# A change to a kernel

A Trainium2 kernel in raw Bass. Each change is traced through the code before it is run; then its result is given, and at the end why.

## The inputs

The reference program's inputs, by name, type and shape:

~~~text
x: float32 [16, 256, 1024]
ctx_2048: float32 [16, 256, 1024]
L0_attn_w_q: float32 [1024, 1024]
L0_attn_w_k: float32 [1024, 1024]
L0_attn_w_v: float32 [1024, 1024]
L0_attn_w_o: float32 [1024, 1024]
L0_ffn_A: float32 [8, 64, 1024]
L0_ffn_B: float32 [8, 1024, 64]
L0_ffn_Wr: float32 [8, 1024]
L0_ffn_br: float32 [8]
~~~

## The kernel

This version passes the check below. Parts that the changes do not touch are left out, as marked.

~~~python
from contextlib import ExitStack
import numpy as np
import concourse.bass as bass
from concourse import mybir
F32 = mybir.dt.float32
F16 = mybir.dt.float16
BF16 = mybir.dt.bfloat16
ALU = mybir.AluOpType
ACT = mybir.ActivationFunctionType
AX = mybir.AxisListType
P = 128
NB = 16
T = 256
NT = T // P
D = 1024
DT = D // P
H = 16
HD = D // H
NPAIR = H // 2
GROUP = 128
NG = D // GROUP
BANK = 512
NJ = 3
PVW = HD + 2
E = 8
R = 64
ER = E * R
ERT = ER // P
# ... lines 29 to 31 left out
E_SCALE = 64.0
LN_EPS = 1e-5
# ... lines 34 to 44 left out
IDENT_DONE = 4
# ... lines 46 to 52 left out
    rows = [slice(HD * e, HD * e + HD) for e in range(2)]
# ... lines 54 to 67 left out
def exponentials(act, prob, least):
    act.activation(prob[:, 0:P], prob[:, 0:P], ACT.Exp, scale=-1.0, bias=least[:, 0:1])
    return act.activation(prob[:, P:3 * P], prob[:, P:3 * P], ACT.Exp, scale=-1.0,
                          bias=least[:, 1:2])
def weights_times_values(pe, out, pT, v, h):
    for q, blocks in ((0, ((0, 0),)), (1, ((1, 0), (2, 1)))):
        for b, kt in blocks:
            for i, j in ((1, 0), (0, 1), (0, 0)):
                last = pe.matmul(out[:, q, 0:HD + 1], pT(i, b), v[:, j, kt, h, :],
# ... lines 77 to 79 left out
def program(nc, x, ctx, w_q, w_k, w_v, w_o, A, B, Wr, br, rope_cos, rope_sin, out):
    scratch = nc.dram_tensor("after_self_attention", (NB, T, D), F32, kind="Internal").ap()
    queries = nc.dram_tensor("queries", (NB, NT, P, 2 * D), F16, kind="Internal").ap()
    with ExitStack() as st:
        def sb(name, shape, dt=F32):
            return st.enter_context(nc.sbuf_tensor(name, shape, dt))
        ident = sb("ident", [P, P])
        mask = sb("mask", [P, 2 * P])
        ps_j = [st.enter_context(nc.psum_tensor(f"ps_j{k}", [P, BANK], F32)) for k in range(NJ)]
        ps_s = [st.enter_context(nc.psum_tensor(f"ps_s{k}", [P, BANK], F32)) for k in range(2)]
        ps_t = [st.enter_context(nc.psum_tensor(f"ps_t{k}", [P, BANK], F32)) for k in range(2)]
# ... lines 91 to 100 stand in the diff
    ident, mask = consts
    ps_j, ps_s, ps_t, ps_ob = banks
# ... lines 103 to 114 stand in the diff
    raw = sb("raw", [P, 2, 2, T])
    swp = sb("swp", [P, 2, T])
    qk = sb("qk", [P, 2, 2, T], F16)
    prob = sb("prob", [P, 2, 3 * P])
    halves = sb("halves", [P, 2, 2, 3 * P], F16)
# ... lines 120 to 125 left out
    nothing = sb("nothing", [P, 1])
    minus_half = sb("minus_half", [P, 1])
    NS = 4
    asum = sb("asum", [P, NS, NG])
    scaleW = sb("scaleW", [P, NS, NG])
    high = sb("high", [P, NS, NG], F16)
    low = sb("low", [P, NS, NG])
    thr = sb("thr", [P, NS, 2, NG])
    def staging(name, slots, pairs):
        with ExitStack() as tmp:
            return [tmp.enter_context(nc.sbuf_tensor(f"{n}_{name}", shape, dt)) for n, shape, dt in
# ... lines 137 to 145 left out
    x_t = x.rearrange("b (n p) d -> (b n) p d", p=P)
    scr_t = scratch.rearrange("b (n p) d -> (b n) p d", p=P)
    q_t = queries.rearrange("b n p d -> (b n) p d")
    GP = NB * NPAIR
# ... lines 150 to 176 left out
    def staged(n):
        if n < NQKV:
            stage, below, sign, rows = first_set
# ... lines 180 to 188 stand in the diff
    step_of = {c: g for g, c in extra.items()}
    NM = NT * NB
    x_load, q_load, q_store, stats_at, apply_at, split_at = {}, {}, {}, {}, {}, {}
    for m in range(2, NM):
        g, second = NPAIR * (m // 2 - 1), m % 2
        x_load[max(g + 3 if second else g - 2, -1)] = m
        stats_at[g + 4 if second else g - 1] = ("x", m)
        apply_at[g + 5 if second else g] = ("x", m)
        split_at[g + 5 if second else g + 2] = ("x", m)
    for m in range(NM):
# ... lines 199 to 205 stand in the diff
    split = {c: n for n, c in enumerate(splits)}
    def in_xin(c):
        return c[1] != 1 if c[0] == "x" else c[1] in (NM - 3, NM - 1)
    def tile(c):
# ... lines 210 to 216 stand in the diff
        return place[c] + 1
    with st:
        def sem(name):
            return st.enter_context(nc.semaphore(name))
        consts_done = sem("consts_done")
# ... lines 222 to 226 left out
        low_done = sem("low_done")
        compared = sem("compared")
        signs = sem("signs")
# ... lines 230 to 235 stand in the diff
        q2T_in = sem("q2T_in")
        res_in = [sem(f"res_in{k}") for k in range(2)]
        x1_out = [sem(f"x1_out{k}") for k in range(2)]
        q_out = sem("q_out")
        swapped = [sem(f"swapped{p}") for p in range(2)]
        j_ready = sem("j_ready")
# ... lines 242 to 266 left out
        zeroed = sem("zeroed")
        block = st.enter_context(nc.Block())
        def freed(c):
            if c[0] == "qk":
                return raw_done, c[1] + 1
            k = place[c] % NBANK
            return j_free[k], len([o for o in order[k:place[c] + 1:NBANK] if o[0] != "qk"])
# ... lines 274 to 284 left out
                return w_in[n % NS], 16 * (n // NS + 1)
            return wo_in[n % 2], 16 * ((n - NQKV) // 2 + 1)
        def weights_transposed(n):
# ... lines 288 to 295 stand in the diff
                    sp.wait_ge(signs, n - NS + 1)
                if n >= NQKV + 2:
                    sp.wait_ge(signs, n - 1)
                sp.dma_start(staged(n)[0], mats[m][t * P:t * P + P]) \
# ... lines 300 to 313 left out
            def load_x(m):
                sp.wait_ge(x_lo, split[before(("x", m))] + 1)
                sp.dma_start(xin[:], x_t[m]).then_inc(x_in, 16)
# ... lines 317 to 371 left out
            for to, source in ((cos, rope_cos), (sin, rope_sin)):
                sp.dma_start(to[:], source).then_inc(tables_in, 16)
# ... lines 374 to 381 left out
            for g in range(GEND):
# ... lines 383 to 388 left out
                if g % NPAIR == 2 and NPAIR < g < GEND - NPAIR:
                    transpose_y(g // NPAIR - 1)
                if g - 2 in split_at and split_at[g - 2][0] == "q":
                    store_queries(split_at[g - 2][1])
                if g in q_store:
# ... lines 394 to 399 stand in the diff
                    transpose_probabilities(g - SCORES)
                for n in tiles_at(g, 1) + tiles_at(g, 2):
# ... lines 402 to 408 stand in the diff
                if place[c] >= NBANK:
                    pe.wait_ge(*freed(order[place[c] - NBANK]))
                return bank(c)
            def queries_and_keys(g):
                b, s = g // NPAIR, g % NPAIR
                to = claim(("qk", g, 0))
# ... lines 415 to 421 left out
                split_product(pe, to[:, T:2 * T], lambda i, a: wkT[:, i, a, bass.ts(s, P)],
                              lambda i, a: xT[:, b % 2, i, a, :], DT).then_inc(j_ready, 1)
# ... lines 424 to 429 left out
            def weighted_sums(g):
# ... lines 431 to 437 left out
                for e in range(2):
                    last = weights_times_values(pe, ps_o[:, e],
                                                lambda i, k: probT[:, e, i, k], v, 2 * t + e)
                last.then_inc(o_ready, 1)
            def product_of_values(c):
                b, j = c[1], c[2]
                to = claim(c)
# ... lines 445 to 448 left out
                split_product(pe, to[:], lambda i, a: xT[:, b % 2, i, a, bass.ts(j // 2, P)],
                              lambda i, a: wvT[:, i, a, bass.ts(j % 2, BANK)], DT) \
                    .then_inc(j_ready, 1)
            def out_projection(c):
                b, j = c[1], c[2]
                to = claim(c)
                pe.wait_ge(yT_in, 32 * (b + 1))
                if b == 0 and j == 0:
                    pe.wait_ge(*weights_transposed(4 * DT - 1))
# ... lines 458 to 467 stand in the diff
                    weighted_sums(g - SUMS)
                if g in extra and extra[g][0] == "v":
# ... lines 470 to 473 left out
        def _(act):
            def scaled_rows(n):
                sign, rows = staged(n)[2:]
# ... lines 477 to 482 left out
                for i, scale in ((0, scaleW), (1, low)):
                    for g in range(NG):
                        cols = bass.ts(g, GROUP)
# ... lines 486 to 491 stand in the diff
                    act.wait_ge(*transposed(splits[split[c] - 1]))
                act.activation(xh[:, 0], tile(c), ACT.Copy).then_inc(x_hi, 1)
            def high_values(c):
                b, j = c[1], c[2]
                act.wait_ge(j_ready, ready(c))
                if b > 0:
                    act.wait_ge(o_ready, NPAIR * (b - 1) + 4 * (j % 2) + 4)
                act.activation(v[:, 0, j // 2, bass.ts(j % 2, H // 2), 0:HD],
                               bank(c)[:].rearrange("p (h d) -> p h d", d=HD),
                               ACT.Copy, scale=1.0 / W_SCALE).then_inc(v_hi, 1)
            def high_y(g):
# ... lines 503 to 506 left out
                act.activation(yh[:, :, 0, bass.ts(t, P)], y[:, g % 2], ACT.Copy).then_inc(y_hi, 1)
            def projection(g):
                act.wait_ge(j_ready, ready(("qk", g, 0)))
                if g > 1:
                    act.wait_ge(qk_done, g - 1)
                act.activation(raw[:, g % 2].rearrange("p w n -> p (w n)"), bank(("qk", g, 0))[:],
                               ACT.Copy, scale=1.0 / W_SCALE).then_inc(raw_done, 1)
# ... lines 514 to 526 left out
            for g in range(GEND):
# ... lines 528 to 531 left out
                if g < GP:
                    projection(g)
                for n in tiles_at(g, 0):
                    scaled_rows(n)
                if 0 <= g - SCORES < GP:
# ... lines 537 to 542 stand in the diff
                    scaled_rows(n)
        @block.gpsimd
        def _(pool):
            def reciprocal_root(c):
                pool.wait_ge(ln_stat, 4 * norm[c] + 4)
                pool.tensor_tensor(rstd[:], rstd[:], minus_half[:], ALU.pow).then_inc(ln_pow, 1)
            def low_tile(c):
                pool.wait_ge(x_hi, split[c] + 1)
                pool.tensor_tensor(xh[:, 1], tile(c), xh[:, 0], ALU.subtract).then_inc(x_lo, 1)
            def sines(g):
                pool.wait_ge(swapped[g % 2], 64 * (g // 2 + 1))
                pool.tensor_tensor(swp[:], swp[:],
                                   sin[:].unsqueeze(1).broadcast_to([P, 2, T]), ALU.mult) \
                    .then_inc(sin_done, 1)
            def low_y(g):
                pair = bass.ts(g % NPAIR, P)
                pool.wait_ge(y_hi, g + 1)
                pool.tensor_tensor(yh[:, :, 1, pair], y[:, g % 2], yh[:, :, 0, pair],
                                   ALU.subtract).then_inc(y_lo, 1)
            def low_probabilities(g):
                for e in range(2):
                    pool.wait_ge(prob_hi, 2 * g + e + 1)
                    pool.tensor_tensor(halves[:, e, 1, :], prob[:, e],
                                       halves[:, e, 0, :],
                                       ALU.subtract).then_inc(prob_lo, 1)
            make_identity(pool, ident, mask, consts_done)
            pool.memset(minus_half[:], -0.5).then_inc(zeroed, 1)
            pool.memset(v[:, 0, :, :, HD:HD + 1], 1.0).then_inc(zeroed, 1)
            pool.memset(v[:, 1, :, :, HD:HD + 1], 0.0).then_inc(zeroed, 1)
            pool.wait_ge(zeroed, 3)
            for c in norms[0:3]:
                reciprocal_root(c)
                if c in splits[0:2]:
                    low_tile(c)
            pool.wait_ge(tables_in, 32)
            for g in range(GEND):
                if 0 <= g - SCORES < GP:
                    sines(g - SCORES)
                if 0 <= g - SUMS - 1 < GP:
                    low_y(g - SUMS - 1)
                if g in stats_at:
                    reciprocal_root(stats_at[g])
                if 0 <= g - SCORES < GP:
                    low_probabilities(g - SCORES)
                if g in split_at:
                    low_tile(split_at[g])
        @block.vector
        def _(dve):
# ... lines 591 to 617 left out
            def tile_stats(c):
# ... lines 619 to 624 left out
                for j in range(2):
                    if c[0] == "q":
                        dve.wait_ge(*freed(("o", c[1] // 2, 2 * (c[1] % 2) + j)))
                    dve.bn_stats(stats[:, j, :], tile(c)[:, bass.ts(j, BANK)]).then_inc(ln_stat, 1)
                dve.wait_ge(ln_stat, 4 * n + 2)
                dve.memset(nothing[:], 0.0)
                dve.bn_aggr(mv[:], stats[:]).then_inc(ln_stat, 1)
                dve.wait_ge(ln_stat, 4 * n + 3)
                dve.tensor_scalar(rstd[:], mv[:, 1:2], LN_EPS, divisor * divisor, ALU.add,
                                  ALU.mult).then_inc(ln_stat, 1)
            def norm_apply(c):
# ... lines 636 to 638 left out
                dve.tensor_scalar(tile(c), tile(c), mv[:, 0:1], rstd[:],
                                  ALU.subtract, ALU.mult).then_inc(ln_done, 1)
            def low_values(c):
                b, j = c[1], c[2]
                heads = bass.ts(j % 2, H // 2)
                dve.wait_ge(v_hi, values.index(c) + 1)
                dve.scalar_tensor_tensor(
                    v[:, 1, j // 2, heads, 0:HD],
# ... lines 647 to 652 stand in the diff
                dve.wait_ge(j_ready, ready(c))
                dve.wait_ge(*sum_loaded(m))
                dve.scalar_tensor_tensor(z, bank(c)[:], 1.0 / W_SCALE, z, ALU.mult, ALU.add) \
                    .then_inc(freed(c)[0], 1)
# ... lines 657 to 663 left out
            def rotated(g):
# ... lines 665 to 670 left out
                dve.tensor_tensor(z, z, swp[:], ALU.add).then_inc(rot_done, 1)
# ... lines 672 to 696 left out
            dve.wait_ge(consts_done, IDENT_DONE)
            dve.wait_ge(tables_in, 32)
            for g in range(GEND):
# ... lines 700 to 707 left out
                if g in apply_at:
                    norm_apply(apply_at[g])
                if g in stats_at:
                    tile_stats(stats_at[g])
                for n in tiles_at(g, 1):
# ... lines 713 to 726 stand in the diff
    ps_l = ps_ob[:, 2 * NT * PVW:2 * NT * PVW + NT * E].rearrange("p (n e) -> p n e", n=NT)
    st = ExitStack()
    def sb(name, shape, dt=F32):
        return st.enter_context(nc.sbuf_tensor(name, shape, dt))
    def sem(name):
        return st.enter_context(nc.semaphore(name))
    x_t = scratch.rearrange("b (n p) d -> b p n d", p=P)
    q_t = queries.rearrange("b n p d -> b p n d")
    ctx_t = ctx.rearrange("b (n p) d -> b p n d", p=P)
    out_t = out.rearrange("b (n p) d -> b p n d", p=P)
    GP = NB * NPAIR
    SUMS = 3
    FIRST, SECOND = range(DT // 2), range(DT // 2, DT)
# ... lines 740 to 757 left out
            tuple(("x", k, 1) for k in range(4)) + (("e", 2, 2),),
            (("e", 3, 2), ("gate", 0, 1)))
# ... lines 760 to 782 stand in the diff
        hg = sb("hg", [P, NT, ER])
        hT = sb("hT", [P, 2, NT, ERT, P], F16)
        prob = sb("prob2", [P, 2, 2, 3 * P])
        halves = sb("halves2", [P, 2, 2, 2, 3 * P], F16)
        probT = sb("probT2", [P, 2, 2, 2, 3, P], F16)
# ... lines 788 to 792 left out
        nothing = sb("nothing2", [P, 1])
        minus_mean = sb("minus_mean", [P, NT])
        offset = sb("offset", [P, NT])
        minus_half = sb("minus_half2", [P, NT])
# ... lines 797 to 799 left out
        gexp = sb("gexp", [P, NT, E])
        rank = sb("rank", [P, NT, E])
        best = sb("best", [P, NT])
        total = sb("total", [P, NT])
        weight = sb("weight", [P, NT])
# ... lines 805 to 810 stand in the diff
        j_free = [sem(f"j_free2_{k}") for k in range(NBANK)]
        hi_done = sem("hi_done2")
# ... lines 813 to 832 left out
        zeroed = sem("zeroed2")
        block = st.enter_context(nc.Block())
        def bank(c):
            return ps_j[place[c] % NBANK]
        def ready(c):
            return place[c] + 1
        def freed(c):
            return j_free[place[c] % NBANK], place[c] // NBANK + 1
# ... lines 841 to 845 left out
        def _(sp):
            def transpose_probabilities(g):
                sp.wait_ge(prob_lo, 2 * g + 2)
                if g > 1:
                    sp.wait_ge(o_ready, g - 1)
                sp.dma_start_transpose(
                    probT[:, g % 2].rearrange("p e i k q -> p (e i k) q"),
                    halves[:, g % 2].rearrange("p e i n -> p (e i n)")) \
                    .then_inc(transposed(g)[0], 16)
            def store(f):
# ... lines 856 to 878 stand in the diff
                sp.wait_ge(out_done[k], 16 * len(range(k, NB, 3)))
        @block.tensor
        def _(pe):
            def claim(c):
                if place[c] >= NBANK:
                    pe.wait_ge(*freed(order[place[c] - NBANK]))
                return bank(c)
            def transposes(src, c):
                to = claim(c)
                for a in range(2):
                    for n in range(NT):
                        last = pe.transpose(to[:, bass.ts(a * NT + n, P)],
                                            src[:, n, bass.ts(2 * c[2] + a, P)], ident[:])
                last.then_inc(j_ready, 1)
# ... lines 893 to 906 stand in the diff
                if t == 0:
                    pe.wait_ge(v_done, 2 * b + 2)
# ... lines 909 to 911 left out
                for e in range(2):
                    last = weights_times_values(pe, ps_o[:, e],
                                                lambda i, k: probT[:, g % 2, e, i, k],
                                                v[:, b % 2], 2 * t + e)
                last.then_inc(o_ready, 1)
            def logits(f):
                pe.wait_ge(*freed(("x", f, 3)))
                pe.wait_ge(y_done, min(NPAIR * (f + 2) - 1 - SUMS, GP))
                for n in range(NT):
                    last = split_product(pe, ps_l[:, n],
                                         lambda i, a: x3T[:, i, a, bass.ts(n, P)],
                                         lambda i, a: rT[:, i, a, :], DT)
                last.then_inc(l_ready, 1)
            def hidden(f, n, part):
                to = claim(("h", f, n)) if part is FIRST else bank(("h", f, n))
                last = split_product(pe, to[:], lambda i, a: x3T[:, i, a, bass.ts(n, P)],
                                     lambda i, a: aT[:, i, a, :], DT, part)
                if part is SECOND:
                    last.then_inc(j_ready, 1)
            def hidden_transposes(f, n):
                to = claim(("t", f, n))
                pe.wait_ge(*freed(("h", f, n)))
                for a in range(ERT):
                    last = pe.transpose(to[:, bass.ts(a, P)], hg[:, n, bass.ts(a, P)], ident[:])
                last.then_inc(j_ready, 1)
            def expert_out(f, j):
                n, half = j // 2, j % 2
                to = claim(("e", f, j))
                pe.wait_ge(*freed(("t", f, n)))
# ... lines 941 to 949 stand in the diff
                if g % NPAIR == NPAIR - 1 and 0 <= g // NPAIR - 1 < NB:
                    logits(g // NPAIR - 1)
                if 0 <= g - SUMS < GP:
# ... lines 953 to 967 left out
        def _(act):
            def high(dst, c):
                act.wait_ge(j_ready, ready(c))
                act.activation(dst, bank(c)[:], ACT.Copy).then_inc(hi_done, 1)
            def pair(k):
                return slice(2 * k, 2 * k + 2)
# ... lines 974 to 979 left out
            def values(b, n):
                if b > 0:
                    act.wait_ge(ctx_in, 16 * b)
                if b > 1:
                    act.wait_ge(o_ready, NPAIR * (b - 1))
                act.activation(v[:, b % 2, 0, n, :, 0:HD],
                               kv[:, n].rearrange("p (h d) -> p h d", d=HD),
                               ACT.Copy).then_inc(v_hi, 1)
            def norm_apply(f, a):
                act.wait_ge(ln_pow, 2 * f + 2)
                if f > 0:
                    act.wait_ge(j_ready, ready(("x", f - 1, 3)))
                act.activation(x3[:, a, :], x2[:, f % 3, a, :], ACT.Identity,
                               scale=rstd[:, a:a + 1], bias=offset[:, a:a + 1]) \
# ... lines 994 to 997 left out
            def probabilities(g):
                for e in range(2):
# ... lines 1000 to 1002 left out
                    act.wait_ge(exp_done, 2 * g + e + 1)
                    if g > 1:
# ... lines 1005 to 1014 stand in the diff
                    norm_apply(r - 1, 1)
                for c in listed(HIGH_AHEAD, g):
                    high(high_of(c), c)
                if g < GP:
# ... lines 1019 to 1024 stand in the diff
                    gate_exp(r - 1)
                if s == 4 and 0 <= r - 1 < NB:
                    norm_apply(r - 1, 0)
                if s == 7 and r + 1 < NB:
                    values(r + 1, 0)
        @block.gpsimd
        def _(pool):
# ... lines 1032 to 1038 left out
            def values(b, n):
                pool.wait_ge(v_hi, 2 * b + n + 1)
                pool.tensor_tensor(v[:, b % 2, 1, n, :, 0:HD],
                                   kv[:, n].rearrange("p (h d) -> p h d", d=HD),
                                   v[:, b % 2, 0, n, :, 0:HD], ALU.subtract) \
# ... lines 1044 to 1051 stand in the diff
                                   x1[:, b % 2, :, pair], ALU.add).then_inc(x2_done, 1)
            def low_probabilities(g):
                for e in range(2):
                    pool.wait_ge(prob_hi, 2 * g + e + 1)
                    pool.tensor_tensor(halves[:, g % 2, e, 1, :], prob[:, g % 2, e],
                                       halves[:, g % 2, e, 0, :],
                                       ALU.subtract).then_inc(prob_lo, 1)
            pool.memset(minus_half[:], -0.5).then_inc(zeroed, 1)
# ... lines 1060 to 1076 stand in the diff
                    values(r, 1)
        @block.vector
        def _(dve):
# ... lines 1080 to 1083 left out
            def norm_sums(n):
# ... lines 1085 to 1088 left out
                for a in range(NT):
                    dve.bn_aggr(mv[:, a, :], stats_x2[:, a]).then_inc(ln_stat, 1)
# ... lines 1091 to 1099 left out
            def low_pair(to, c):
                a = slice(2 * c[2], 2 * c[2] + 2)
                low(to[:, 1, a, :], to[:, 0, a, :], c)
# ... lines 1103 to 1139 left out
            def gated(f, n):
# ... lines 1141 to 1144 left out
                dve.tensor_tensor(hg[:, n].rearrange("p (e r) -> p e r", e=E),
                                  bank(c)[:].rearrange("p (e r) -> p e r", e=E),
                                  gate[:, n].unsqueeze(2).broadcast_to([P, E, R]),
                                  ALU.mult).then_inc(freed(c)[0], 1)
# ... lines 1149 to 1155 left out
            def normalised(g):
                b, t = g // NPAIR, g % NPAIR
                dve.wait_ge(o_ready, g + 1)
                dve.reciprocal(rinv[:], ps_o[:, :, :, HD]).then_inc(recip_done, 1)
                if t == 0 and b > 2:
                    dve.wait_ge(out_done[b % 3], 16 * (b // 3))
                dve.wait_ge(recip_done, g + 1)
                dve.tensor_tensor(
                    x2[:, b % 3, :, bass.ts(t, P)].rearrange("p n (e d) -> p e n d", e=2),
# ... lines 1165 to 1176 stand in the diff
                    normalised(g - SUMS)
                for kind, b, k in listed(LAST, g):
                    if kind == "k":
                        low_pair(kT[:, b % 2], ("k", b, k))
                    elif kind == "x":
# ... lines 1182 to 1186 left out
                    elif kind == "e":
                        add_expert_out(b, k)
                    else:
# ... lines 1190 to 1195 stand in the diff
                if s == 3 and 0 <= r - 1 < NB:
# ... lines 1197 to 1279 stand in the diff
                                                  / np.float32(half))).astype(np.float32)
    angle = np.outer(freq, np.arange(T, dtype=np.float32)).astype(np.float64)
    cos = np.tile(np.cos(angle), (4, 1))
# ... lines 1283 to 1299 left out
~~~

## The check

Each version is built for the chip and then run in the instruction-level simulator with its race detector on. The run must end, and the outputs must be finite and agree with the reference within bounds. A version can fail by a data race, a semaphore race, a deadlock, NaN or inf, wrong values, a read of memory that it has not written, or a refusal by the build. The simulator fills memory that was never written with NaN and refuses most reads of bytes that still belong to an earlier tile.

## Change 1, to the kernel above

~~~diff
--- before.py
+++ after.py
@@ -91,10 +91,19 @@
         ps_o = st.enter_context(nc.psum_tensor("ps_o", [P, BANK], F32))
         banks = (ps_j, ps_s, ps_t, ps_o)
         consts = (ident, mask)
+        with ExitStack() as tmp:
+            begun = second_half_inputs(nc, tmp, "ahead")
         self_attention(nc, consts, banks, (w_q, w_k, w_v, w_o), rope_cos, rope_sin, x, scratch,
-                       queries)
-        second_half(nc, consts, banks, A, B, Wr, br, scratch, queries, ctx, out)
-def self_attention(nc, consts, banks, mats, rope_cos, rope_sin, x, scratch, queries):
+                       queries, A, B, Wr, br, ctx, begun)
+        second_half(nc, consts, banks, scratch, queries, ctx, begun, out)
+def second_half_inputs(nc, st, name):
+    def sb(what, shape, dt=F32):
+        return st.enter_context(nc.sbuf_tensor(f"{what}_{name}", shape, dt))
+    return (sb("aT", [P, 2, DT, ER], F16), sb("bT", [P, 2, ERT, D], F16), sb("kv", [P, NT, D]),
+            sb("rT", [P, 2, DT, E], F16), sb("bias", [P, E]), sb("rank_of", [P, E]),
+            sb("kT", [P, 2, 2, DT, T], F16), sb("qT0", [P, NT, 2 * D], F16))
+def self_attention(nc, consts, banks, mats, rope_cos, rope_sin, x, scratch, queries, A, B, Wr, br,
+                   ctx, begun):
     st = ExitStack()
     def sb(name, shape, dt=F32):
         return st.enter_context(nc.sbuf_tensor(name, shape, dt))
@@ -103,12 +112,18 @@
     ps_j = ps_j + ps_t
     ps_o = ps_ob[:, 0:2 * NT * PVW].rearrange("p (e n d) -> p e n d", e=2, n=NT)
     NBANK = len(ps_j)
+    with ExitStack() as tmp:
+        second_half_inputs(nc, tmp, "place")
+        a_in = tmp.enter_context(nc.sbuf_tensor("a_in", [P, ERT, D], F32))
+        b_in = tmp.enter_context(nc.sbuf_tensor("b_in", [P, DT, ER], F32))
+        r_in = tmp.enter_context(nc.sbuf_tensor("r_in", [E, D], F32))
+    aT, bT, kv, rT, bias, rank_of, kT, qT0 = begun
     wqT, wkT, wvT = [sb(f"wT{m}", [P, 2, DT, D], F16) for m in range(3)]
+    xT = sb("xT", [P, 2, 2, DT, T], F16)
     xin = sb("xin", [P, D])
     cos = sb("cos", [P, T])
     sin = sb("sin", [P, T])
     xh = sb("xh", [P, 2, D], F16)
-    xT = sb("xT", [P, 2, 2, DT, T], F16)
     y = sb("y", [P, 2, NT, P])
     yh = sb("yh", [P, NT, 2, D], F16)
     v = sb("v", [P, 2, NT, H, HD + 1], F16)
@@ -180,9 +195,14 @@
             return stage[:, n % NS], below[:], sign[:, n % 2], rows[:, n % 2]
         stage, below, sign, rows = last_set
         return stage[:, n % 2], below[:], sign[:, 0], rows[:, 0]
+    NX = 2 * ERT + DT + 1
+    experts = {GP: list(range(3)), GP + 1: list(range(3, 10)), GP + 2: list(range(10, NX + 4))}
+    def experts_at(g):
+        return [("w", 0, c) for c in experts.get(g, [])]
     order = []
     for g in range(GEND):
         order += [("qk", g, 0)] if g < GP else []
+        order += experts_at(g)
         order += [extra[g]] if g in extra else []
     place = {c: n for n, c in enumerate(order)}
     values = [c for c in order if c[0] == "v"]
@@ -199,7 +219,8 @@
         g = step_of["o", m // 2, 2 * (m % 2) + 1]
         q_load[g - 2 if m >= NM - 3 else g - 1] = m
         q_store[g + 1] = m
-        stats_at[g + 1], apply_at[g + 2], split_at[g + 2] = ("q", m), ("q", m), ("q", m)
+        if m < NM - NT:
+            stats_at[g + 1], apply_at[g + 2], split_at[g + 2] = ("q", m), ("q", m), ("q", m)
     norms = [("x", 0), ("x", 1)] + [stats_at[g] for g in sorted(stats_at)]
     splits = [("x", 0), ("x", 1)] + [split_at[g] for g in sorted(split_at)]
     norm = {c: n for n, c in enumerate(norms)}
@@ -210,7 +231,7 @@
         return xin[:] if in_xin(c) else xres[:].rearrange("p k i -> p (k i)")
     def before(c):
         users = [o for o in splits if in_xin(o) == in_xin(c)]
-        return users[users.index(c) - 1]
+        return users[users.index(c) - 1 if c in users else -1]
     def bank(c):
         return ps_j[place[c] % NBANK]
     def ready(c):
@@ -230,6 +251,12 @@
         halved = sem("halved")
         wT_in = [sem(f"wT_in{p}") for p in range(2)]
         woT_in = sem("woT_in")
+        a_loaded = [sem(f"a_loaded{k}") for k in range(ERT)]
+        b_loaded = sem("b_loaded")
+        r_loaded = sem("r_loaded")
+        kv_in = sem("kv_in")
+        begun_in = sem("begun_in")
+        ahead_hi = sem("ahead_hi")
         x_first = [sem(f"x_first{k}") for k in range(2)]
         x_in = sem("x_in")
         xT_in = [sem(f"xT_in{k}") for k in range(2)]
@@ -288,8 +315,38 @@
             if n < NQKV:
                 return wT_in[n % 2], 16 * (n // 2 + 1)
             return woT_in, 16 * (n - NQKV + 1)
+        def halves_of(c):
+            if c < 2 * ERT:
+                k, j = c // 2, c % 2
+                return [aT[:, i, 4 * j:4 * j + 4, bass.ts(k, P)] for i in range(2)]
+            if c < 2 * ERT + DT:
+                return [bT[:, i, :, bass.ts(c - 2 * ERT, P)] for i in range(2)]
+            if c < NX:
+                return [rT[:, i] for i in range(2)]
+            return [kT[:, 0, i, 2 * (c - NX):2 * (c - NX) + 2, :] for i in range(2)]
+        def bank_of(c):
+            to = halves_of(c)[0]
+            n = to.shape[1] * to.shape[2]
+            return bank(("w", 0, c))[:, 0:n].rearrange("p (a n) -> p a n", a=to.shape[1])
+        def factor(c):
+            return E_SCALE if c < NX else 1.0
         @block.sync
         def _(sp):
+            def load_experts():
+                sp.wait_ge(j_ready, ready(("v", NB - 1, 3)))
+                rows = A.rearrange("e r d -> (e r) d")
+                for k in range(ERT):
+                    sp.dma_start(a_in[:, k], rows[k * P:k * P + P]).then_inc(a_loaded[k], 16)
+                for k in range(DT):
+                    sp.dma_start(b_in[:, k].rearrange("p (e r) -> p e r", e=E),
+                                 B[:, k * P:k * P + P, :].rearrange("e p r -> p e r")) \
+                        .then_inc(b_loaded, 16)
+                sp.dma_start(r_in[:], Wr).then_inc(r_loaded, 16)
+            def load_first():
+                sp.wait_ge(j_ready, ready(("qk", GP - 1, 0)))
+                sp.dma_start(kv[:], ctx[0].rearrange("(n p) d -> p n d", p=P)).then_inc(kv_in, 16)
+                sp.dma_start(qT0[:], queries[0].rearrange("n p d -> p n d")).then_inc(begun_in, 16)
+                sp.dma_start(bias[:], br.partition_broadcast(P)).then_inc(begun_in, 16)
             def load_weights(n):
                 m, t = tiles[n]
                 if NS <= n < NQKV:
@@ -394,6 +451,10 @@
                     store_sum(q_store[g])
                 if g < GP:
                     swap(g)
+                if g == GP - 4:
+                    load_experts()
+                if g == GP:
+                    load_first()
                 for n in tiles_at(g, 0):
                     transpose_weights(n)
                 if 0 <= g - SCORES < GP:
@@ -402,7 +463,8 @@
                     transpose_weights(n)
             for k in range(2):
                 sp.wait_ge(x1_out[k], 16 * NB)
-            sp.wait_ge(q_out, 16 * NM)
+            sp.wait_ge(q_out, 16 * (NM - NT))
+            sp.wait_ge(begun_in, 32)
         @block.tensor
         def _(pe):
             def claim(c):
@@ -458,10 +520,42 @@
                 split_product(pe, to[:], lambda i, a: yT[:, i, a, bass.ts(j // 2, P)],
                               lambda i, a: woT[:, i, a, bass.ts(j % 2, BANK)], DT) \
                     .then_inc(j_ready, 1)
+            def expert_transposes(c):
+                to = claim(("w", 0, c))
+                if c < 2 * ERT:
+                    k, j = c // 2, c % 2
+                    if j == 0:
+                        pe.wait_ge(a_loaded[k], 16)
+                    for a in range(4):
+                        last = pe.transpose(to[:, bass.ts(a, P)],
+                                            a_in[:, k, bass.ts(4 * j + a, P)], ident[:])
+                elif c < 2 * ERT + DT:
+                    if c == 2 * ERT:
+                        pe.wait_ge(b_loaded, 16 * DT)
+                    for a in range(ERT):
+                        last = pe.transpose(to[:, bass.ts(a, P)],
+                                            b_in[:, c - 2 * ERT, bass.ts(a, P)], ident[:])
+                elif c < NX:
+                    pe.wait_ge(r_loaded, 16)
+                    for a in range(DT):
+                        last = pe.transpose(to[:, bass.ts(a, E)],
+                                            r_in[:, bass.ts(a, P)], ident[0:E, 0:E])
+                else:
+                    if c == NX:
+                        pe.wait_ge(kv_in, 16)
+                    for a in range(2):
+                        for n in range(NT):
+                            last = pe.transpose(to[:, bass.ts(a * NT + n, P)],
+                                                kv[:, n, bass.ts(2 * (c - NX) + a, P)], ident[:])
+                last.then_inc(j_ready, 1)
             pe.wait_ge(zeroed, 3)
             for g in range(GEND):
                 if g < GP:
                     queries_and_keys(g)
+                if g == GP:
+                    pe.wait_ge(consts_done, IDENT_DONE)
+                for c in experts.get(g, []):
+                    expert_transposes(c)
                 if 0 <= g - SCORES < GP:
                     scores(g - SCORES)
                 if 0 <= g - SUMS < GP:
@@ -486,6 +580,10 @@
                         last = act.activation(rows[:, i, cols], sign[:, cols], ACT.Copy,
                                               scale=scale[:, n % NS, g:g + 1])
                     last.then_inc(halved, 1)
+            def high_ahead(c):
+                act.wait_ge(j_ready, ready(("w", 0, c)))
+                act.activation(halves_of(c)[0], bank_of(c), ACT.Copy, scale=factor(c)) \
+                    .then_inc(ahead_hi, 1)
             def high_tile(c):
                 act.wait_ge(ln_done, norm[c] + 1)
                 if split[c] > 0:
@@ -537,6 +635,8 @@
                     probabilities(g - SCORES)
                 for n in tiles_at(g, 1):
                     scaled_rows(n)
+                for c in experts.get(g, []):
+                    high_ahead(c)
                 if g in split_at:
                     high_tile(split_at[g])
                 for n in tiles_at(g, 2):
@@ -647,6 +747,11 @@
                     bank(c)[:].rearrange("p (h d) -> p h d", d=HD),
                     1.0 / W_SCALE, v[:, 0, j // 2, heads, 0:HD],
                     ALU.mult, ALU.subtract).then_inc(freed(c)[0], 1)
+            def low_ahead(c):
+                dve.wait_ge(ahead_hi, c + 1)
+                dve.scalar_tensor_tensor(halves_of(c)[1], bank_of(c), factor(c), halves_of(c)[0],
+                                         ALU.mult, ALU.subtract) \
+                    .then_inc(freed(("w", 0, c))[0], 1)
             def add_projection(c):
                 m = 2 * c[1] + c[2] // 2
                 z = tile(("q", m))[:, bass.ts(c[2] % 2, BANK)]
@@ -713,14 +818,17 @@
                     ternary(n)
                 if 0 <= g - SCORES < GP:
                     maxima(g - SCORES)
+                for c in experts.get(g, []) if g < GP + 2 else []:
+                    low_ahead(c)
                 if 0 <= g - SUMS < GP:
                     normalised(g - SUMS)
+                for c in experts.get(g, []) if g == GP + 2 else []:
+                    low_ahead(c)
                 for n in tiles_at(g, 2):
                     ternary(n)
-def second_half(nc, consts, banks, A, B, Wr, br, scratch, queries, ctx, out):
+def second_half(nc, consts, banks, scratch, queries, ctx, begun, out):
     ident, mask = consts
     ps_j, ps_s, ps_t, ps_ob = banks
-    ps_e = ps_j
     ps_j = ps_j + ps_t
     NBANK = len(ps_j)
     ps_o = ps_ob[:, 0:2 * NT * PVW].rearrange("p (e n d) -> p e n d", e=2, n=NT)
@@ -760,23 +868,21 @@
     def listed(table, g):
         return [(c[0], g // NPAIR - c[2], c[1]) + c[3:] for c in table[g % NPAIR]
                 if 0 <= g // NPAIR - c[2] < NB]
-    order = [("k", 0, k) for k in range(4)]
+    order = []
     for g in range(GEND):
         order += [c[0:3] for c in listed(EXTRA, g) if c[3] is not SECOND]
     place = {c: n for n, c in enumerate(order)}
     with st:
-        aT = sb("aT", [P, 2, DT, ER], F16)
-        bT = sb("bT", [P, 2, ERT, D], F16)
-        rT = sb("rT", [P, 2, DT, E], F16)
-        bias = sb("bias", [P, E])
-        rank_of = sb("rank_of", [P, E])
-        kv = sb("kv", [P, NT, D])
+        second_half_inputs(nc, st, "kept")
+        aT, bT, kv, rT, bias, rank_of, kT, qT0 = begun
+        qT = [qT0, sb("qT1", [P, NT, 2 * D], F16)]
         v = sb("v2", [P, 2, 2, NT, H, HD + 1], F16)
-        kT = sb("kT", [P, 2, 2, DT, T], F16)
-        qT = sb("qT", [P, 2, NT, 2 * D], F16)
         x1 = sb("x1", [P, 2, NT, D])
-        expert_weights(nc, ident, ps_e, aT, bT, rT, bias, rank_of, A, B, Wr, br,
-                       ((kv[:], ctx_t[0]), (qT[:, 0], q_t[0]), (x1[:, 0], x_t[0])))
+        q_last = sb("q_last", [P, NT, D])
+        qh_last = sb("qh_last", [P, NT, 2, D], F16)
+        q_stats = sb("q_stats", [P, NT, 2, 6])
+        q_mv = sb("q_mv", [P, NT, 2])
+        q_rstd = sb("q_rstd", [P, NT])
         x2 = sb("x2", [P, 3, NT, D])
         x3 = sb("x3", [P, NT, D])
         x3T = sb("x3T", [P, 2, DT, T], F16)
@@ -805,6 +911,12 @@
         onehot = sb("onehot", [P, NT, E])
         gate = sb("gate", [P, NT, E])
         ctx_in, x1_in = sem("ctx_in"), sem("x1_in")
+        q_last_in = sem("q_last_in")
+        q_stat = sem("q_stat")
+        q_pow = sem("q_pow")
+        q_norm = sem("q_norm")
+        q_hi = sem("q_hi")
+        q_lo = sem("q_lo")
         qT_in = [sem(f"qT_in{k}") for k in range(2)]
         out_done = [sem(f"out_done{k}") for k in range(3)]
         j_ready = sem("j_ready2")
@@ -856,23 +968,32 @@
                 for j in range(4):
                     sp.wait_ge(*freed(("e", f, j)))
                 sp.dma_start(out_t[f], x2[:, f % 3]).then_inc(out_done[f % 3], 16)
+            def transpose_last_queries(n):
+                sp.wait_ge(q_lo, n + 1)
+                sp.dma_start_transpose(qT[(NB - 1) % 2][:, n].rearrange("p (a q) -> p a q", q=P),
+                                       qh_last[:, n].rearrange("p i d -> p (i d)")) \
+                    .then_inc(q_last_in, 16)
+            sp.dma_start(x1[:, 0], x_t[0]).then_inc(x1_in, 16)
             for g in range(GP):
                 b, s = g // NPAIR, g % NPAIR
                 if s == 1 and b + 1 < NB:
-                    sp.wait_ge(j_ready, ready(("k", b, 3)))
+                    if b > 0:
+                        sp.wait_ge(j_ready, ready(("k", b, 3)))
                     sp.wait_ge(v_done, 2 * b + 2)
                     sp.dma_start(kv[:], ctx_t[b + 1]).then_inc(ctx_in, 16)
                 if s == 0 and b >= 3:
                     store(b - 3)
-                if s == 2 and b + 1 < NB:
+                if s == 2 and b + 2 < NB:
                     if b > 0:
                         sp.wait_ge(s_ready, H * b)
-                    sp.dma_start(qT[:, (b + 1) % 2], q_t[b + 1]).then_inc(qT_in[(b + 1) % 2], 16)
+                    sp.dma_start(qT[(b + 1) % 2][:], q_t[b + 1]).then_inc(qT_in[(b + 1) % 2], 16)
                 if s == 4 and b + 1 < NB:
                     if b > 0:
                         sp.wait_ge(x2_done, NPAIR * b)
                     sp.dma_start(x1[:, (b + 1) % 2], x_t[b + 1]).then_inc(x1_in, 16)
                 transpose_probabilities(g)
+                if b == NB - 2 and s >= NPAIR - NT:
+                    transpose_last_queries(s - (NPAIR - NT))
             for f in range(NB - 3, NB):
                 store(f)
             for k in range(3):
@@ -893,14 +1014,16 @@
             def scores(g):
                 b, t = g // NPAIR, g % NPAIR
                 slot = b % 2
-                if t == 0:
+                if t == 0 and b > 0:
                     pe.wait_ge(*freed(("k", b, 3)))
-                    if b > 0:
+                    if b < NB - 1:
                         pe.wait_ge(qT_in[slot], 16 * ((b + 1) // 2))
+                    else:
+                        pe.wait_ge(q_last_in, 16 * NT)
                 if g > 0:
                     pe.wait_ge(max_done, 4 * g)
                 causal_scores(pe, ps_s,
-                              lambda i, r, n: qT[r, slot, n, bass.ts(DT * i + t, P)],
+                              lambda i, r, n: qT[slot][r, n, bass.ts(DT * i + t, P)],
                               lambda i, r: kT[r, slot, i, t], s_ready)
             def weighted_sums(g):
                 b, t = g // NPAIR, g % NPAIR
@@ -941,9 +1064,7 @@
                 split_product(pe, to[:], lambda i, a: hT[:, i, n, a, :],
                               lambda i, a: bT[:, i, a, bass.ts(half, BANK)], ERT) \
                     .then_inc(j_ready, 1)
-            pe.wait_ge(zeroed, 5)
-            for k in range(4):
-                transposes(kv, ("k", 0, k))
+            pe.wait_ge(zeroed, 5 + E)
             for g in range(GEND):
                 if g < GP:
                     scores(g)
@@ -1005,10 +1126,9 @@
                         act.wait_ge(*transposed(g - 2))
                     act.activation(halves[:, g % 2, e, 0, :], prob[:, g % 2, e], ACT.Copy) \
                         .then_inc(prob_hi, 1)
-            for k in range(4):
-                high(kT[:, 0, 0, pair(k), :], ("k", 0, k))
-            for n in range(NT):
-                values(0, n)
+            def high_last_queries(n):
+                act.wait_ge(q_norm, n + 1)
+                act.activation(qh_last[:, n, 0], q_last[:, n], ACT.Copy).then_inc(q_hi, 1)
             for g in range(GEND):
                 r, s = g // NPAIR, g % NPAIR
                 if s == 5 and 0 <= r - 1 < NB:
@@ -1019,6 +1139,10 @@
                     probabilities(g)
                 for c in listed(HIGH_BEHIND, g):
                     high(high_of(c), c)
+                if g < NT:
+                    values(0, g)
+                if r == NB - 2 and s >= NPAIR - NT:
+                    high_last_queries(s - (NPAIR - NT))
                 if s == 0 and 1 <= r < NB:
                     values(r, 1)
                 if s == 7 and 0 <= r - 1 < NB:
@@ -1044,8 +1168,8 @@
                     .then_inc(v_done, 1)
             def residual(g):
                 b, t = g // NPAIR, g % NPAIR
-                if t == 0 and b > 0:
-                    pool.wait_ge(x1_in, 16 * b)
+                if t == 0:
+                    pool.wait_ge(x1_in, 16 * (b + 1))
                 pool.wait_ge(y_done, g + 1)
                 pair = bass.ts(t, P)
                 pool.tensor_tensor(x2[:, b % 3, :, pair], x2[:, b % 3, :, pair],
@@ -1060,17 +1184,31 @@
             for b in range(2):
                 pool.memset(v[:, b, 0, :, :, HD:HD + 1], 1.0).then_inc(zeroed, 1)
                 pool.memset(v[:, b, 1, :, :, HD:HD + 1], 0.0).then_inc(zeroed, 1)
-            pool.wait_ge(zeroed, 5)
-            for n in range(NT):
-                values(0, n)
+            for e in range(E):
+                pool.memset(rank_of[:, e:e + 1], float(E - e)).then_inc(zeroed, 1)
+            pool.wait_ge(zeroed, 5 + E)
+            def last_root():
+                pool.wait_ge(q_stat, 3 * NT + 1)
+                pool.tensor_tensor(q_rstd[:], q_rstd[:], minus_half[:], ALU.pow) \
+                    .then_inc(q_pow, 1)
+            def low_last_queries(n):
+                pool.wait_ge(q_hi, n + 1)
+                pool.tensor_tensor(qh_last[:, n, 1], q_last[:, n], qh_last[:, n, 0],
+                                   ALU.subtract).then_inc(q_lo, 1)
             for g in range(GEND):
                 r, s = g // NPAIR, g % NPAIR
                 if s == 4 and 0 <= r - 1 < NB:
                     reciprocal_root(r - 1)
+                if r == NB - 2 and s == NPAIR - NT:
+                    last_root()
                 if 0 <= g - SUMS < GP:
                     residual(g - SUMS)
                 if g < GP:
                     low_probabilities(g)
+                if g < NT:
+                    values(0, g)
+                if r == NB - 2 and s >= NPAIR - NT:
+                    low_last_queries(s - (NPAIR - NT))
                 if s == 7 and r + 1 < NB:
                     values(r + 1, 0)
                 if s == 0 and 1 <= r < NB:
@@ -1165,12 +1303,30 @@
                     ps_o[:, :, :, 0:HD],
                     rinv[:].unsqueeze(3).broadcast_to([P, 2, NT, HD]),
                     ALU.mult).then_inc(y_done, 1)
-            for k in range(4):
-                low_pair(kT[:, 0], ("k", 0, k))
+            def last_stats():
+                dve.wait_ge(x1_in, 16 * NB)
+                for n in range(NT):
+                    for j in range(2):
+                        dve.bn_stats(q_stats[:, n, j, :],
+                                     x1[:, (NB - 1) % 2, n, bass.ts(j, BANK)]).then_inc(q_stat, 1)
+                dve.wait_ge(q_stat, 2 * NT)
+                dve.memset(nothing[:], 0.0)
+                for n in range(NT):
+                    dve.bn_aggr(q_mv[:, n, :], q_stats[:, n]).then_inc(q_stat, 1)
+                dve.wait_ge(q_stat, 3 * NT)
+                dve.tensor_scalar(q_rstd[:], q_mv[:, :, 1], LN_EPS, float(HD), ALU.add,
+                                  ALU.mult).then_inc(q_stat, 1)
+            def last_queries(n):
+                dve.wait_ge(q_pow, 1)
+                dve.tensor_scalar(q_last[:, n], x1[:, (NB - 1) % 2, n], q_mv[:, n, 0:1],
+                                  q_rstd[:, n:n + 1], ALU.subtract, ALU.mult).then_inc(q_norm, 1)
+            dve.wait_ge(zeroed, 5 + E)
             for g in range(GEND):
                 r, s = g // NPAIR, g % NPAIR
                 if g < GP:
                     maxima(g)
+                if r == NB - 2 and s >= NPAIR - NT:
+                    last_queries(s - (NPAIR - NT))
                 if s == 7 and 0 <= r - 1 < NB:
                     biased_logits(r - 1)
                 if 0 <= g - SUMS < GP:
@@ -1190,6 +1346,8 @@
                         if k == 0:
                             gate_second(b)
                         gated(b, k)
+                if r == NB - 2 and s == NPAIR - NT - 1:
+                    last_stats()
                 if s == 7 and r < NB:
                     dve.wait_ge(x2_done, NPAIR * r + NPAIR // 2)
                     half_stats(r, 0)
@@ -1197,83 +1355,6 @@
                     dve.wait_ge(x2_done, NPAIR * r)
                     half_stats(r - 1, 1)
                     norm_sums(r - 1)
-def expert_weights(nc, ident, ps, aT, bT, rT, bias, rank_of, A, B, Wr, br, early):
-    with ExitStack() as st:
-        a_in = st.enter_context(nc.sbuf_tensor("a_in", [P, ERT, D], F32))
-        b_in = st.enter_context(nc.sbuf_tensor("b_in", [P, DT, ER], F32))
-        r_in = st.enter_context(nc.sbuf_tensor("r_in", [E, D], F32))
-        loaded = [st.enter_context(nc.semaphore(f"{n}_in_sem")) for n in ("b", "r", "bias")]
-        a_loaded = [st.enter_context(nc.semaphore(f"a_loaded{k}")) for k in range(ERT)]
-        early_in = st.enter_context(nc.semaphore("early_in2"))
-        moved = st.enter_context(nc.semaphore("moved"))
-        hi_kept = st.enter_context(nc.semaphore("hi_kept"))
-        lo_kept = st.enter_context(nc.semaphore("lo_kept"))
-        block = st.enter_context(nc.Block())
-        def place(c):
-            if c < 2 * ERT:
-                k, j = c // 2, c % 2
-                return [aT[:, i, 4 * j:4 * j + 4, bass.ts(k, P)] for i in range(2)]
-            if c < 2 * ERT + DT:
-                return [bT[:, i, :, bass.ts(c - 2 * ERT, P)] for i in range(2)]
-            return [rT[:, i] for i in range(2)]
-        def product(c):
-            n = DT * E if c == 2 * ERT + DT else BANK
-            return ps[c % NJ][:, 0:n].rearrange("p (a n) -> p a n", a=DT if n < BANK else 4)
-        @block.sync
-        def _(sp):
-            rows = A.rearrange("e r d -> (e r) d")
-            for k in range(ERT):
-                sp.dma_start(a_in[:, k], rows[k * P:k * P + P]).then_inc(a_loaded[k], 16)
-            for k in range(DT):
-                sp.dma_start(b_in[:, k].rearrange("p (e r) -> p e r", e=E),
-                             B[:, k * P:k * P + P, :].rearrange("e p r -> p e r")) \
-                    .then_inc(loaded[0], 16)
-            sp.dma_start(r_in[:], Wr).then_inc(loaded[1], 16)
-            sp.dma_start(bias[:], br.partition_broadcast(P)).then_inc(loaded[2], 16)
-            for to, source in early:
-                sp.dma_start(to, source).then_inc(early_in, 16)
-            sp.wait_ge(loaded[2], 16)
-            sp.wait_ge(early_in, 16 * len(early))
-        @block.gpsimd
-        def _(pool):
-            for e in range(E):
-                pool.memset(rank_of[:, e:e + 1], float(E - e))
-        @block.tensor
-        def _(pe):
-            for c in range(2 * ERT + DT + 1):
-                if c >= NJ:
-                    pe.wait_ge(lo_kept, c - NJ + 1)
-                if c < 2 * ERT:
-                    k, j = c // 2, c % 2
-                    if j == 0:
-                        pe.wait_ge(a_loaded[k], 16)
-                    for a in range(4):
-                        last = pe.transpose(ps[c % NJ][:, bass.ts(a, P)],
-                                            a_in[:, k, bass.ts(4 * j + a, P)], ident[:])
-                elif c < 2 * ERT + DT:
-                    if c == 2 * ERT:
-                        pe.wait_ge(loaded[0], 16 * DT)
-                    for a in range(ERT):
-                        last = pe.transpose(ps[c % NJ][:, bass.ts(a, P)],
-                                            b_in[:, c - 2 * ERT, bass.ts(a, P)], ident[:])
-                else:
-                    pe.wait_ge(loaded[1], 16)
-                    for a in range(DT):
-                        last = pe.transpose(ps[c % NJ][:, bass.ts(a, E)],
-                                            r_in[:, bass.ts(a, P)], ident[0:E, 0:E])
-                last.then_inc(moved, 1)
-        @block.scalar
-        def _(act):
-            for c in range(2 * ERT + DT + 1):
-                act.wait_ge(moved, c + 1)
-                act.activation(place(c)[0], product(c), ACT.Copy, scale=E_SCALE) \
-                    .then_inc(hi_kept, 1)
-        @block.vector
-        def _(dve):
-            for c in range(2 * ERT + DT + 1):
-                dve.wait_ge(hi_kept, c + 1)
-                dve.scalar_tensor_tensor(place(c)[1], product(c), E_SCALE, place(c)[0],
-                                         ALU.mult, ALU.subtract).then_inc(lo_kept, 1)
 def rope_tables():
     half = HD // 2
     freq = (np.float32(1) / np.float32(10000) ** (np.arange(half, dtype=np.float32)
~~~

### Trace

**Step 1, hunks in order.**
- `program`: temporary "ahead" allocation; the `begun` handles go to both halves.
- `self_attention` head: "place", `a_in`, `b_in`, `r_in` laid out and released; `xT` moves directly behind `wvT`.
- `order`: `("w",0,c)` entries, c = 0..20, at steps 128, 129, 130 on the five banks.
- Query norms of m = 30, 31 leave `stats_at`, `apply_at`, `split_at`; `before` gains a fallback.
- Six new semaphore names; helpers `halves_of`, `bank_of`, `factor`.
- SP: `load_experts` at step 124, `load_first` at 128, final `q_out` count 480, `begun_in` 32.
- PE, ACT, DVE: expert transposes, high parts, low parts.
- Second half: `kept` inputs, `qT` as a list, `q_last` buffers, six semaphores, `x1_in` counts raised by one load, batch-15 queries computed locally, `rank_of` memsets, the batch-0 k and v prologues changed, `expert_weights` removed.

**Step 2, addresses.** Bytes from the base after `ident`, `mask`: aT 0–16384, bT –32768, kv –40960, rT –41216, bias –41248, rank_of –41280, kT –57664, qT0 –65856, a_in –82240, b_in –98624, r_in –102720. The residents are wqT 0–32768, wkT –65536, wvT –98304, xT –131072. The "ahead", "place" and "kept" calls all start at the same base. The inputs thus lie in the weights; b_in's last 320 bytes and r_in lie in xT slot 0 (98304–114688).

**Step 3, does `load_experts` overwrite live data?** It waits `j_ready` for `("v", NB - 1, 3)`. wvT has no later reader. xT slot 0 belongs to batch 14, whose last reader on PE is qk(119). Could v(15,3) precede that? `high_values(15,1)` waits `o_ready` 8·14+8 = 120, reached only by `weighted_sums(119)`, which PE runs after qk(119); that wait holds ACT and not the product on PE, so the sequence of v products only likely sits beyond it, as the `extra` table is unprinted. Batch 15 uses slot 1, and matmuls complete in order. No conflict appears.

**Step 4, `load_first` and the ACT/DVE writes.** kv and qT0 wait for qk(127), the last reader of wkT. aT and bT are written after `j_ready` of a w transpose, which follows qk(127). The DRAM read of `queries[0]` depends on stores made about a hundred steps earlier; the `q_out` wait before reuse of the staging buffer is in left-out lines.

**Step 5, banks.** PE does qk, w, scores, sums, extra; `order` has qk, w, extra, the same sequence for bank users. With an extra at each of the last steps, w0 takes the bank of the extra at 125, w1 of qk126 (`raw_done`), w2 of the extra at 126, w5 of w0. `freed` counts only non-qk entries, and all these increments come from DVE, apparently in `order` sequence. ACT then DVE read each bank under `ahead_hi`, c+1, and PE refills after `j_free`. No pair shares a bank unordered.

**Step 6, can steps 128–130 lock?** At 128 PE transposes w0..w2, then scores(127); ACT does probabilities(127), then high 0..2; DVE does maxima(127), then low 0..2. At 129 w8 needs low 3, which DVE issues before `normalised(127)`, so the weighted sums behind w9 on PE block nothing. At 130 there are eleven transposes: w10 needs w5, done in DVE step 129; w15 needs w10, done in step 130. The SP loads they need were issued at 124 and 128. The chain advances.

**Step 7, shapes.** `NX` = 8+8+1 = 17. `bank_of` gives 4·128, 4·128, 8·8, 2·256 columns, all at most 512. Scales are 64 for experts and 1.0 for k. `b_loaded` wants 128 from eight DMAs. PE waits for `consts_done` before using `ident`.

**Step 8, dropped norms.** For q30 `before` gives the last xres split, q28; for q31 the last xin split, q29 (split at about 129, later than x31 at 117). The loads therefore wait for the true previous user. Query stores are 30, matching 16·30.

**Step 9, `x1_in`.** Load b+1 shares a semaphore with load b: can increments mix? SP reaches step 8b+4 after `transpose_probabilities(8b+3)`, waiting `prob_lo`. Pool issues those low parts after `residual(8b)`, which waited 16(b+1). So load b has landed before load b+1 starts, b = 0 included. The total is 256, the count in `last_stats`.

**Step 10, batch-15 queries.** DVE step 117: four stats → 4, two aggregates → 6, `tensor_scalar` → 7; Pool waits 7 at 118. The factor 64 under power −0.5 gives 1/8. DVE `last_queries` → ACT high → Pool low → SP transpose at 118 and 119; PE waits 32 at step 120. Slot 1's old readers, batch 13, finished before `prob_lo` of 118. The Trainium skill forbids transposing streams from different queues in flight together; all of these issue from SP. The dtype is two-byte and the destination is SBUF. Loads per slot are seven: 16·7 for b = 13 and 14.

**Step 11, second-half start.** Removed waits: `early_in`, the bias wait and the block's own ordering; `begun_in`, `kv_in`, `x1_in` and the end of the first block replace them. `zeroed` is 1+4+8 = 13. `v_done` 2 for b = 0 comes from Pool step 1, and SP waits for it at its own step 1, before transpose 1. Does Pool step 1 need that SP step? `low_probabilities(1)` and ACT `probabilities(1)` have no `transposed` wait for g ≤ 1. A trap exists only if the unseen tables put a k transpose's high part in step 1 on ACT ahead of `values(0, 1)`; in the steady state the kv load is only issued at s = 1, so nothing printed shows this.

**Step 12, space.** The large listed tensors in the second half, with the constants, sum to 192576 bytes against about 208 KiB. About 20 KB remains for the unprinted tensors, which cannot be totalled; the printed neighbours `nothing`, `best` and the like are small.

**Step 13, weighing.** No fault follows from printed lines. The riskiest access is `r_in` and `b_in` landing in `xT` slot 0, closed by the `j_ready` wait on v(15,3) if that product comes after qk(119), as is likely. Residual doubt lies in the schedule tables and the `q_out` wait. The forecast is a pass.

Verdict before the run: it passes the check (chance of passing: 79 in 100).

### Result

The version deadlocked.

~~~text
DeadlockException: Deadlock detected!
simulate(): machine quiescent with 17 timeline(s) still parked — deadlock:
  core 0 I-25542: parked on SemWait { wait: SyncWait { sync_type: semaphore, id: 199, ant_name: Some("o_ready2"), wait_mode: sem_ge_imm, wait_value: Some(118), wait_reg: None }, receive_overhead_ns: 0 }
  core 0 I-32476: parked on SemWait { wait: SyncWait { sync_type: semaphore, id: 172, ant_name: Some("q_last_in"), wait_mode: sem_ge_imm, wait_value: Some(32), wait_reg: None }, receive_overhead_ns: 12 }
  core 0 I-35214: parked on SemWait { wait: SyncWait { sync_type: semaphore, id: 193, ant_name: Some("max_done2"), wait_mode: sem_ge_imm, wait_value: Some(482), wait_reg: None }, receive_overhead_ns: 8 }
  core 0 I-36226: parked on SemWait { wait: SyncWait { sync_type: semaphore, id: 201, ant_name: Some("y_done2"), wait_mode: sem_ge_imm, wait_value: Some(118), wait_reg: None }, receive_overhead_ns: 35 }
[cut]
~~~

## Trying a fix

The printed timelines close a cycle; the rest of the message is cut. `o_ready2` 118 is SP's `g - 1` in `transpose_probabilities(119)`. That count comes from `weighted_sums(117)`, which PE runs in step 120 after `scores(120)`. PE is parked there on `q_last_in` 32. The second 16 comes from `transpose_last_queries(1)`, which the change placed after `transpose_probabilities(119)` on SP. `y_done2` 118 is Pool's `residual(117)` in step 120, a consequence; `max_done2` 482 is likely ACT's wait for the maxima of step 120. Pool has therefore already passed `low_last_queries(1)`, so `q_lo` is 2. A repair can let SP issue the query transpose without waiting for PE step 120. Swapping the two SP calls does this and keeps every wait; moving PE's wait would not be valid, because `scores(120)` reads those queries.

~~~diff
--- before.py
+++ after.py
@@ -992,7 +992,7 @@
                         sp.wait_ge(x2_done, NPAIR * b)
                     sp.dma_start(x1[:, (b + 1) % 2], x_t[b + 1]).then_inc(x1_in, 16)
-                transpose_probabilities(g)
                 if b == NB - 2 and s >= NPAIR - NT:
                     transpose_last_queries(s - (NPAIR - NT))
+                transpose_probabilities(g)
             for f in range(NB - 3, NB):
                 store(f)
~~~

SP at step 119 now waits only for `q_lo` 2, which Pool reached in the failing run without `transpose_probabilities(119)`. PE then gets `q_last_in` 32 and produces `o_ready` 118. `q_lo` 1 still follows `low_probabilities(118)`, so the readers of slot 1 in batch 13 remain ordered before the write. No count or space changes. The risk left is a fault in batch 15 or a race or wrong value that the deadlock hid. Chance of passing: 85 in 100.

The patched version passed the check.

The run confirms that the swapped SP calls cure the deadlock, and that batch 15 agrees with the reference; the patched version was not run on a chip. The probability transposes of steps 118 and 119 now queue behind `q_lo` 1 and 2. The forecast's "now waits only for `q_lo` 2" holds up to the query transpose; `prob_lo` 240 and `o_ready` 118 follow it.

## Why change 1 failed

One queue issues in order, so a wait holds back every later DMA on it, even one that does not depend on it. Before the change, SP loaded batch 15's queries at step 114, well ahead of the waits of the last steps of batch 14. The code alone makes the new waits unsatisfiable, so a chip would hang too (not run); the Trainium skill's page on debugging hangs lists unsatisfiable semaphore waits as a cause.

The trace in hindsight. Step 10 went wrong. It noted that SP transposes "at 118 and 119; PE waits 32 at step 120", and checked counts, slot reuse and stream rules, but never which SP wait stands in front of the second transpose. It assumed that an earlier step number on SP means an earlier completion. The printed `sp.wait_ge(o_ready, g - 1)`, set beside PE's order of scores and then sums three steps behind, was enough to find the cycle, so step 13's "No fault follows from printed lines" does not stand. The second half's call of `weighted_sums` is in a left-out line, on which the try rests too; the printed guard `if 0 <= g - SUMS < GP:` gives its place and step, and the parked `o_ready2` 118 fits it.

Step 6 did hunt for a lock, but only over steps 128 to 130 of the first half. Step 11 did so only at the start of the second.

Step 2 doubles the size of `xT`. It takes 2·2·8·256·2 = 16384 bytes, so it ends at 114688 and its slot 0 is 98304–106496; `r_in` still ends inside that slot, at 102720. The bank counts rest on the left-out `extra` table: step 5's "w5 of w0" holds only if no extra entry stands at step 128, and step 6's "w10 needs w5" only if none stands at step 129. Neither point bears on the failure.

To carry over. When a new DMA is placed on a queue and another engine gains a wait for it, list the waits ahead of it on that queue, its own included. Check that none needs, directly or through other engines, an instruction which the waiting engine issues after its new wait.
